# A change to a kernel

A Trainium2 kernel in raw Bass. Each change is traced through the code before it is run; then its result is given, and at the end why.

## The inputs

The reference program's inputs, by name, type and shape:

~~~text
x: float32 [12500, 64]
src: int32 [412500]
dst: int32 [412500]
edge_attr_32: float32 [412500, 32]
L0_gnn_W1: float32 [96, 128]
L0_gnn_b1: float32 [128]
L0_gnn_W2: float32 [128, 64]
L0_gnn_b2: float32 [64]
L0_gnn_W3: float32 [128, 128]
L0_gnn_b3: float32 [128]
L0_gnn_W4: float32 [128, 64]
L0_gnn_b4: float32 [64]
~~~

## The kernel

This version passes the check below. Parts that the changes do not touch are left out, as marked.

~~~python
from contextlib import ExitStack
import concourse.bass as bass
from concourse import mybir
F32 = mybir.dt.float32
BF16 = mybir.dt.bfloat16
I32 = mybir.dt.int32
ALU = mybir.AluOpType
ACT = mybir.ActivationFunctionType
AX = mybir.AxisListType
P = 128
N_NODES, F_X, F_E, HID, F_OUT = 12500, 64, 32, 128, 64
N_EDGES = 412500
EPS = 1e-5
TPG = 4
GROUP = TPG * P
GROUPS = -(-N_EDGES // GROUP)
BODY = 13
TURNS = GROUPS // BODY
PARTS = ((0, 7), (7, BODY))
WINDOW = 64
NODE_TILES = -(-N_NODES // P)
PAIRS = NODE_TILES // 2
PAIR = 2 * P
NODES_PAD = NODE_TILES * P
CHUNKS = 7
# ... lines 26 to 35 stand in the diff
    ctx = ExitStack()
    with ctx:
        def sb(name, shape, dt=F32):
            return ctx.enter_context(nc.sbuf_tensor(name, shape, dt))
        def pb(name, shape):
            return ctx.enter_context(nc.psum_tensor(name, shape, F32))
        def sem(name):
            return ctx.enter_context(nc.semaphore(name))
        agg = sb("agg", [P, 2, NODES_PAD + WINDOW])
        hT = sb("hT", [P, PAIRS, P])
        dst_rel = sb("dst_rel", [P, GROUPS * TPG])
        dst_int = dst_rel[:, :].bitcast(I32)
        base_i = sb("base_i", [1, GROUPS], I32)
        base_f = sb("base_f", [1, GROUPS])
        limit = sb("limit", [1, GROUPS])
        gat = sb("gat", [P, BODY, GROUP])
# ... lines 52 to 63 stand in the diff
        b2row = sb("b2row", [P, F_OUT])
        w3x = sb("w3x", [P, 2, HID])
        w3a = sb("w3a", [F_OUT, HID])
        w4s = sb("w4s", [P, F_OUT])
        b1b = sb("b1b", [P, HID])
        b4b = sb("b4b", [P, F_OUT])
# ... lines 70 to 75 stand in the diff
        iotaf = sb("iotaf", [P, WINDOW])
        viol = sb("viol", [P, 3])
        vsum = sb("vsum", [1, 1])
        flag = sb("flag", [1, 1], I32)
# ... lines 80 to 107 stand in the diff
        pad_zeroed = sem("pad_zeroed")
        pool_consts = sem("pool_consts")
        dve_consts = sem("dve_consts")
        iota_up = sem("iota_up")
        base_copied = sem("base_copied")
        base_spread = sem("base_spread")
        rel_ready = sem("rel_ready")
        limit_ready = sem("limit_ready")
        low_checked = sem("low_checked")
        all_checked = sem("all_checked")
# ... lines 118 to 124 stand in the diff
        ln_var = sem("ln_var")
        ln_std = sem("ln_std")
        ln_rstd = sem("ln_rstd")
        ln_scaled = sem("ln_scaled")
        h_turned = sem("h_turned")
# ... lines 130 to 137 stand in the diff
        gathered = [sem(f"gathered{s}") for s in range(BODY)]
        edge_mm = sem("edge_mm")
        summed = sem("summed")
        relued = sem("relued")
        selected = sem("selected")
        window_mm = sem("window_mm")
        accumulated = sem("accumulated")
        xpair_in = sem("xpair_in")
        cnt_clamped = sem("cnt_clamped")
        cnt_inverted = sem("cnt_inverted")
        w2_mm = sem("w2_mm")
        averaged = sem("averaged")
        w3_mm = sem("w3_mm")
        g_relued = sem("g_relued")
        w4_mm = sem("w4_mm")
        y_biased = sem("y_biased")
        y_ready = sem("y_ready")
        y_out = sem("y_out")
        gen_in = sem("gen_in")
        gen_gathered = sem("gen_gathered")
        gen_edge_mm = sem("gen_edge_mm")
        gen_dst_f = sem("gen_dst_f")
        gen_summed = sem("gen_summed")
        gen_relued = sem("gen_relued")
        gen_iota_up = sem("gen_iota_up")
        gen_selected = sem("gen_selected")
        gen_stepped = sem("gen_stepped")
        gen_mm = sem("gen_mm")
        gen_acc = sem("gen_acc")
        def done(i, s):
            return i * BODY + (BODY + s + 1)
        def user_before(s, bufs):
# ... lines 170 to 175 stand in the diff
            eng.wait_ge(flag_ready, 1)
            taken = eng.value_load(flag[0:1, 0:1])
            with eng.If(taken == 0):
                fast()
            with eng.Else():
                general()
# ... lines 182 to 193 stand in the diff
                             src_t[:, bass.ds(i * (BODY * TPG) + lo * TPG, (hi - lo) * TPG)])\
                  .then_inc(idx_in[h], 16)
# ... lines 196 to 211 stand in the diff
            sp.dma_start(b3c[:, :], b3.rearrange("(h a) -> h a", a=1)).then_inc(weights_in, 16)
            sp.wait_ge(pad_zeroed, 1)
# ... lines 214 to 233 stand in the diff
                    for h, (lo, hi) in enumerate(PARTS):
                        if pair is not None and h == 1:
                            node_store(pair)
                        for s in range(lo, hi):
                            sp.wait_ge(gathered[s], i * (16 * TPG) + 16 * TPG)
                        settle(sp)
                        sp.wait_ge(edge_mm, done(i, hi - 1))
                        load_part(i + 1, h)
                        if pair is not None and h == 0:
                            node_load(pair)
                with sp.Fori(0, LAG) as i:
# ... lines 245 to 254 stand in the diff
                    sp.dma_start(gen_dst_i, dst_t[:, bass.ds(k * TPG, TPG)]).then_inc(gen_in, 16)
                    sp.dma_start(edg[:, 0, :], edge_t[:, bass.ds(k * P, P)]).then_inc(gen_in, 16)
                with sp.Fori(0, PAIRS) as c:
                    node_load(c)
                    node_store(c)
# ... lines 260 to 268 stand in the diff
            pool.memset(b2row[:, :], 0.0).then_inc(pad_zeroed, 1)
            pool.memset(ident[:, :], 0.0).then_inc(pool_consts, 1)
            pool.iota(iotaf[:, :], [[1, WINDOW]], base=0, channel_multiplier=0,
                      allow_small_or_imprecise_dtypes=True).then_inc(pool_consts, 1)
            pool.iota(limit[:, :], [[PAIR, TURNS], [0, BODY]], base=-PAIR * (LAG - 1), channel_multiplier=0,
                      allow_small_or_imprecise_dtypes=True).then_inc(pool_consts, 1)
# ... lines 275 to 297 stand in the diff
                            if s == lo:
                                pool.wait_ge(idx_in[h], i * 16 + 16)
                        pool.wait_ge(window_mm, done(i, s - BODY))
                        settle(pool)
# ... lines 302 to 307 stand in the diff
                    pool.wait_ge(gen_in, k * 48 + 48)
                    settle(pool)
                    for j in range(TPG):
                        gather(0, j, gen_gathered)
# ... lines 312 to 329 stand in the diff
                   .then_inc(bias_in, 16)
            act.dma_start(b1b[:, :], b1.partition_broadcast(P)).then_inc(bias_in, 16)
# ... lines 332 to 362 stand in the diff
            act.wait_ge(weights_in, 16 * 12)
            def fast():
                def turn(i, pair):
                    for s in range(BODY):
                        act.wait_ge(summed, done(i, s))
                        nc.scalar.activation(gat[:, s, :], gat[:, s, :], ACT.Relu).then_inc(relued, 1)
                        if pair is not None and s == 5:
                            node_relu(pair)
                with act.Fori(0, LAG) as i:
                    turn(i, None)
                with act.Fori(0, EARLY_PAIRS) as c:
                    turn(c + LAG, c)
                for c in range(EARLY_PAIRS, PAIRS):
                    node_relu(c)
            def general():
                with act.Fori(0, GROUPS) as k:
                    act.wait_ge(gen_summed, k + 1)
                    nc.scalar.activation(gat[:, 0, :], gat[:, 0, :], ACT.Relu).then_inc(gen_relued, 1)
                with act.Fori(0, PAIRS) as c:
                    node_relu(c)
# ... lines 383 to 389 stand in the diff
                                      base_f[0:1, h * (GROUPS // 2):(h + 1) * (GROUPS // 2)],
                                      start=True, stop=True)
# ... lines 392 to 420 stand in the diff
                                        start=True, stop=True)
            def node_w2(c):
                cols = bass.ds(c * PAIR, PAIR)
                nc.tensor.matmul(s2_ps, w2s[:, :], agg[:, 0, cols], start=True, stop=False)
                nc.tensor.matmul(s2_ps, b2row[:, :], agg[:, 1, cols], start=False, stop=True).then_inc(w2_mm, 1)
            def node_w3(c):
                pe.wait_ge(averaged, c + 1)
                nc.tensor.matmul(g_ps, w3a[:, :], mean[:, :], start=True, stop=False)
                for q in range(2):
                    mm = nc.tensor.matmul(g_ps[:, q * P:(q + 1) * P], w3x[:, q, :],
                                          hT[:, bass.ds(c, 1), :].rearrange("p a n -> p (a n)"),
                                          start=False, stop=(q == 1))
                mm.then_inc(w3_mm, 1)
            def node_w4(c):
                pe.wait_ge(g_relued, c + 1)
                for q in range(2):
                    mm = nc.tensor.matmul(o_ps[:, q * F_OUT:(q + 1) * F_OUT], gact[:, q * P:(q + 1) * P],
                                          w4s[:, :], start=True, stop=True)
                mm.then_inc(w4_mm, 1)
            def fast():
                def window_sums(i, s):
                    pe.wait_ge(relued, done(i, s))
                    pe.wait_ge(selected, done(i, s))
                    pe.wait_ge(accumulated, done(i, user_before(s, 2)))
                    for j in range(TPG):
                        nc.tensor.matmul(wps[:, s % 2, 0:WINDOW], gat[:, s, j * P:(j + 1) * P], sel[:, s % 2, j, :],
                                         start=(j == 0), stop=(j == TPG - 1))
                    for j in range(TPG):
                        mm = nc.tensor.matmul(wps[:, s % 2, WINDOW:2 * WINDOW], onesb[:, :],
                                              sel[:, s % 2, j, :].bitcast(BF16)[:, 1::2],
                                              start=(j == 0), stop=(j == TPG - 1))
                    mm.then_inc(window_mm, 1)
                def turn(i, pair):
                    for s in range(BODY):
                        for h, (lo, hi) in enumerate(PARTS):
                            if s == lo:
                                pe.wait_ge(edg_in[h], i * 16 + 16)
# ... lines 458 to 461 left out
                        if pair is not None and s == 2:
                            pe.wait_ge(accumulated, done(i, -1))
                            node_w2(pair)
                        if pair is not None and s == 4:
                            node_w3(pair)
                        if pair is not None and s == 6:
                            node_w4(pair)
                    window_sums(i, BODY - 1)
                with pe.Fori(0, LAG) as i:
                    turn(i, None)
                with pe.Fori(0, EARLY_PAIRS) as c:
                    turn(c + LAG, c)
                pe.wait_ge(accumulated, done(TURNS, -1))
                for c in range(EARLY_PAIRS, PAIRS):
                    node_w2(c)
                    node_w3(c)
                    node_w4(c)
            def general():
                with pe.Fori(0, GROUPS) as k:
                    pe.wait_ge(gen_in, k * 48 + 48)
                    edge_products(0, 0).then_inc(gen_edge_mm, 1)
                    pe.wait_ge(gen_relued, k + 1)
                    settle(pe)
                    with pe.Fori(0, PAIRS) as b:
                        pe.wait_ge(gen_selected, k * PAIRS + b + 1)
                        for j in range(TPG):
                            nc.tensor.matmul(gen_ps[:, 0, :], gat[:, 0, j * P:(j + 1) * P], gen_sel[:, j, :],
                                             start=(j == 0), stop=(j == TPG - 1))
                        for j in range(TPG):
                            mm = nc.tensor.matmul(gen_ps[:, 1, :], onesb[:, :],
                                                  gen_sel[:, j, :].bitcast(BF16)[:, 1::2],
                                                  start=(j == 0), stop=(j == TPG - 1))
                        mm.then_inc(gen_mm, 1)
                pe.wait_ge(gen_acc, (GROUPS + 1) * PAIRS)
                with pe.Fori(0, PAIRS) as c:
                    node_w2(c)
                    node_w3(c)
                    node_w4(c)
# ... lines 500 to 505 stand in the diff
            nc.vector.memset(onesf[:, :], 1.0).then_inc(dve_consts, 1)
# ... lines 507 to 522 stand in the diff
                                               scalar=-1.0 / F_X, in1=v, op0=ALU.mult, op1=ALU.add)\
# ... lines 524 to 545 stand in the diff
                nc.vector.tensor_tensor(
                    dst_rel[:, half].rearrange("p (g j) -> p g j", j=TPG),
                    dst_int[:, half].rearrange("p (g j) -> p g j", j=TPG),
# ... lines 549 to 579 stand in the diff
                  .then_inc(cnt_clamped, 1)
                dve.wait_ge(cnt_clamped, c + 1)
                nc.vector.reciprocal(rcnt[:, :], rcnt[:, :]).then_inc(cnt_inverted, 1)
            def node_mean(c):
# ... lines 584 to 590 stand in the diff
                                        o_ps.rearrange("p (i f) -> p i f", f=F_OUT),
# ... lines 592 to 598 stand in the diff
                    rel = dst_rel[:, bass.ds(i * (BODY * TPG) + s * TPG, TPG)]
                    nc.vector.tensor_tensor(sel[:, s % 2, :, :],
                                            iota_ps.unsqueeze(1).to_broadcast([P, TPG, WINDOW]),
                                            rel.unsqueeze(2).to_broadcast([P, TPG, WINDOW]), ALU.is_equal)\
                      .then_inc(selected, 1)
                def add_sources(i, s):
                    dve.wait_ge(edge_mm, done(i, s))
                    dve.wait_ge(gathered[s], i * (16 * TPG) + 16 * TPG)
                    nc.vector.tensor_tensor(gat[:, s, :], mps[:, s % 2, :], gat[:, s, :], ALU.add).then_inc(summed, 1)
                def accumulate(i, s):
                    base = dve.value_load(base_i[0:1, bass.ds(i * BODY + s, 1)], min_val=0, max_val=NODES_PAD)
                    dve.wait_ge(window_mm, done(i, s))
                    dve.wait_ge(accumulated, done(i, s - 1))
                    window = agg[:, :, bass.ds(base, WINDOW)]
                    nc.vector.tensor_tensor(window,
                                            wps[:, s % 2, 0:2 * WINDOW].rearrange("p (c w) -> p c w", c=2),
                                            window, ALU.add).then_inc(accumulated, 1)
                def turn(i, pair):
                    for s in range(BODY):
                        select(i, s)
                        add_sources(i, s)
                        if s >= 1:
                            accumulate(i, s - 1)
                        if pair is not None and s == 1:
                            node_counts(pair)
                        if pair is not None and s == 3:
                            node_mean(pair)
                        if pair is not None and s == 7:
                            node_result(pair)
                    accumulate(i, BODY - 1)
                with dve.Fori(0, LAG) as i:
                    turn(i, None)
                with dve.Fori(0, EARLY_PAIRS) as c:
                    turn(c + LAG, c)
                dve.wait_ge(accumulated, done(TURNS, -1))
# ... lines 634 to 640 stand in the diff
                    dve.wait_ge(gen_in, k * 48 + 48)
                    nc.vector.tensor_copy(gen_dst, gen_dst_i).then_inc(gen_dst_f, 1)
                    dve.wait_ge(gen_edge_mm, k + 1)
                    dve.wait_ge(gen_gathered, k * (16 * TPG) + 16 * TPG)
                    nc.vector.tensor_tensor(gat[:, 0, :], mps[:, 0, :], gat[:, 0, :], ALU.add).then_inc(gen_summed, 1)
                    dve.wait_ge(gen_dst_f, k + 1)
# ... lines 647 to 658 stand in the diff
                with dve.Fori(0, PAIRS) as c:
                    node_counts(c)
                    node_mean(c)
                    node_result(c)
            path(dve, fast, general)
def kernel(x, src, dst, edge_attr_32, L0_gnn_W1, L0_gnn_b1, L0_gnn_W2, L0_gnn_b2, L0_gnn_W3, L0_gnn_b3,
           L0_gnn_W4, L0_gnn_b4):
    import numpy as np
    import concourse.bacc as bacc
    from concourse.bass_utils import run_bass_kernel_spmd
    x_pad = np.zeros((NODES_PAD, F_X), np.float32)
    x_pad[:N_NODES] = np.asarray(x)
    src_pad = np.zeros(GROUPS * GROUP, np.int32)
    src_pad[:N_EDGES] = np.asarray(src)
    dst_pad = np.full(GROUPS * GROUP, N_NODES, np.int32)
    dst_pad[:N_EDGES] = np.asarray(dst)
    edge_pad = np.zeros((GROUPS * GROUP, F_E), np.float32)
    edge_pad[:N_EDGES] = np.asarray(edge_attr_32)
    arrays = {
        "x_t": x_pad.reshape(NODE_TILES, P, F_X).transpose(1, 0, 2).reshape(P, NODE_TILES * F_X),
        "src_t": src_pad.reshape(GROUPS * TPG, P).T,
        "dst_t": dst_pad.reshape(GROUPS * TPG, P).T,
        "edge_t": edge_pad.reshape(GROUPS, TPG, P, F_E).transpose(1, 3, 0, 2).reshape(TPG * F_E, GROUPS * P),
        "w1": L0_gnn_W1, "b1": L0_gnn_b1, "w2": L0_gnn_W2, "b2": L0_gnn_b2,
        "w3": L0_gnn_W3, "b3": L0_gnn_b3, "w4": L0_gnn_W4, "b4": L0_gnn_b4,
    }
    arrays = {f"in_{name}": np.ascontiguousarray(a) for name, a in arrays.items()}
    nc = bacc.Bacc("TRN2", target_bir_lowering=False, num_devices=1)
    args = [nc.dram_tensor(name, a.shape, mybir.dt.from_np(a.dtype), kind="ExternalInput").ap()
            for name, a in arrays.items()]
    y = nc.dram_tensor("out_y", (P, NODE_TILES * F_OUT), F32, kind="ExternalOutput").ap()
    gnn_layer(nc, *args, y)
    r = run_bass_kernel_spmd(nc, [arrays], core_ids=[0])
    y_np = np.asarray(r.results[0]["out_y"])
    return np.ascontiguousarray(y_np.reshape(P, NODE_TILES, F_OUT).transpose(1, 0, 2).reshape(NODES_PAD, F_OUT)[:N_NODES])
~~~

## The check

Each version is built for the chip and then run in the instruction-level simulator with its race detector on. The run must end, and the outputs must be finite and agree with the reference within bounds. A version can fail by a data race, a semaphore race, a deadlock, NaN or inf, wrong values, a read of memory that it has not written, or a refusal by the build. The simulator fills memory that was never written with NaN and refuses most reads of bytes that still belong to an earlier tile. The race detector takes semaphore waits and drains, with what follows from them, as order. Queue order serves between TensorE's matmuls and transposes, except in the row-tile case below; on another engine it does not order a compute instruction's write after an earlier compute instruction's read, whatever the distance. It also counts as data races, when nothing orders them, two engines on one PSUM bank and 32-partition quadrant, reads included; two matmuls from different row tiles of one tiling mode into one bank and quadrant; and two Pool instructions in which different Q7 cores both read or both write the same 16 partitions, the cores being counted from each operand's start partition. A wait on an engine's compute instruction covers its earlier compute instructions. Most reads of SBUF or PSUM bytes last written under another tensor's name are refused, padding included.

## Change 1, to the kernel above

~~~diff
--- before.py
+++ after.py
@@ -26,10 +26,14 @@
 CPAIRS = PAIRS // CHUNKS
 CTILES = 2 * CPAIRS
 CCOLS = CTILES * F_X
-LAG = 15
+X_BUFS = 3
+PIECES = ((0, 2), (2, 4), (4, 6), (6, 7))
+TURNED = ((0, 4), (4, 7))
+HALVES = ((0, 8), (8, 14))
+LAG = 14
 EARLY_PAIRS = TURNS - LAG
 assert GROUPS == TURNS * BODY and NODE_TILES == 2 * PAIRS and PAIRS == CHUNKS * CPAIRS
-assert CHUNKS % 2 == 1
+assert PIECES[-1][1] == TURNED[-1][1] == CPAIRS and HALVES[-1][1] == CTILES
 def gnn_layer(nc, x_t, src_t, dst_t, edge_t, w1, b1, w2, b2, w3, b3, w4, b4, y_t):
     proj = nc.dram_tensor("projected_nodes", [NODES_PAD, HID], F32, kind="Internal").ap()
     proj_tiles = proj.rearrange("(i p) h -> p i h", p=P)
@@ -52,12 +56,11 @@
         edg = sb("edg", [P, BODY, P])
         idx = sb("idx", [P, BODY * TPG], I32)
         sel = sb("sel", [P, 2, TPG, WINDOW])
-        xin = sb("xin", [P, 2, CCOLS])
         sq = sb("sq", [P, CCOLS])
         lnsum = sb("lnsum", [P, CTILES])
         lnvar = sb("lnvar", [P, CTILES])
         lnstd = sb("lnstd", [P, CTILES])
-        lnrstd = sb("lnrstd", [P, CTILES])
+        lnrstd = sb("lnrstd", [P, 2, CTILES])
         w1x = sb("w1x", [P, 2 * HID])
         w1e = sb("w1e", [P, TPG, HID])
         w2s = sb("w2s", [P, F_OUT])
@@ -70,6 +73,7 @@
         b3c = sb("b3c", [P, 1])
         epsc = sb("epsc", [P, 1])
         windc = sb("windc", [P, 1])
+        zero = sb("zero", [P, 1])
         ident = sb("ident", [P, P])
         onesf = sb("onesf", [P, P])
         onesb = sb("onesb", [P, P], BF16)
@@ -80,28 +84,28 @@
         rcnt = sb("rcnt", [F_OUT, PAIR])
         mean = sb("mean", [F_OUT, PAIR])
         gact = sb("gact", [P, PAIR])
-        xpair = sb("xpair", [P, 2 * F_X])
+        xpair = sb("xpair", [P, 2, 2 * F_X])
         ypair = sb("ypair", [P, 2 * F_OUT])
         slots = gat[:, :, :].rearrange("p s n -> p (s n)")
         pout = slots[:, 0:2 * CTILES * HID].rearrange("p (b i h) -> p b i h", b=2, h=HID)
-        trash = slots[:, 2 * CTILES * HID:2 * CTILES * HID + GROUPS * TPG // 2].bitcast(BF16)
+        xin = slots[:, 2 * CTILES * HID:2 * CTILES * HID + X_BUFS * CCOLS].rearrange("p (b n) -> p b n", b=X_BUFS)
+        trash = edg[:, :, :].rearrange("p g e -> p (g e)").bitcast(BF16)[:, 0:GROUPS * TPG]
         gen_iota = slots[:, 1 * GROUP:1 * GROUP + PAIR]
         gen_sel = slots[:, 2 * GROUP:4 * GROUP].rearrange("p (j w) -> p j w", j=TPG)
         gen_dst = slots[:, 4 * GROUP:4 * GROUP + TPG]
         gen_dst_i = slots[:, 5 * GROUP:5 * GROUP + TPG].bitcast(I32)
-        mps = pb("mps", [P, 2, GROUP])
-        wps = pb("wps", [P, 2, 512])
-        ips = pb("ips", [P, 512])
-        nps = pb("nps", [P, 3, 512])
-        iota_ps = ips[:, 0:WINDOW]
-        s2_ps = nps[0:F_OUT, 0, 0:PAIR]
-        g_ps = nps[:, 1, 0:PAIR]
-        o_ps = nps[:, 2, 0:2 * F_OUT]
-        tps = mps[:, :, :].rearrange("p b (q n) -> p b q n", q=4)
-        ups = wps
-        base_ps = nps[:, 0:2, 0:GROUPS // 2]
-        viol_ps = nps[0:1, 2, 0:3]
-        gen_ps = wps[:, 0, :].rearrange("p (c n) -> p c n", c=2)
+        banks = pb("banks", [P, 8, 512])
+        mps = banks[:, 0:2, :]
+        wps = banks[:, 2:4, :]
+        iota_ps = banks[:, 4, 0:WINDOW]
+        s2_ps = banks[0:F_OUT, 5, 0:PAIR]
+        g_ps = banks[:, 6, 0:PAIR]
+        o_ps = banks[:, 7, 0:2 * F_OUT]
+        tps = banks[:, 0:2, :].rearrange("p b (q n) -> p b q n", n=P)
+        ups = [banks[:, k, :] for k in (2, 3, 5, 6)]
+        base_ps = banks[:, 5:7, 0:GROUPS // 2]
+        viol_ps = banks[0:1, 7, 0:3]
+        gen_ps = banks[:, 2, :].rearrange("p (c n) -> p c n", c=2)
         weights_in = sem("weights_in")
         bias_in = sem("bias_in")
         dst_in = sem("dst_in")
@@ -118,7 +122,7 @@
         viol_summed = sem("viol_summed")
         vsum_ready = sem("vsum_ready")
         flag_ready = sem("flag_ready")
-        x_in = [sem(f"x_in{b}") for b in range(2)]
+        x_in = [sem(f"x_in{b}") for b in range(X_BUFS)]
         ln_sum = sem("ln_sum")
         ln_centred = sem("ln_centred")
         ln_squared = sem("ln_squared")
@@ -130,8 +134,9 @@
         h_kept = sem("h_kept")
         projected = sem("projected")
         biased = sem("biased")
-        proj_out = [sem(f"proj_out{b}") for b in range(2)]
-        agg_zeroed = sem("agg_zeroed")
+        proj_out = [[sem(f"proj_out{b}{half}") for half in range(2)] for b in range(2)]
+        agg_zeroed_pool = sem("agg_zeroed_pool")
+        agg_zeroed_act = sem("agg_zeroed_act")
         settled = sem("settled")
         idx_in = [sem(f"idx_in{h}") for h in range(2)]
         edg_in = [sem(f"edg_in{h}") for h in range(2)]
@@ -170,6 +175,16 @@
             if s >= bufs:
                 return s - bufs
             return max(q for q in range(BODY) if q % bufs == s % bufs) - BODY
+        def table_written(eng):
+            for b in range(2):
+                for half in range(2):
+                    eng.wait_ge(proj_out[b][half], 16 * ((CHUNKS + 1 - b) // 2))
+        agg_flat = agg[:, :, :].rearrange("p c n -> p (c n)")
+        clear = agg_flat.shape[1] // (2 * CHUNKS)
+        assert clear * 2 * CHUNKS <= agg_flat.shape[1] < (clear + 1) * 2 * CHUNKS
+        def cleared(part):
+            lo = part * clear
+            return agg_flat[:, lo:lo + clear] if part < 2 * CHUNKS - 1 else agg_flat[:, lo:]
         def settle(eng):
             eng.sem_inc(settled, 1)
         def path(eng, fast, general):
@@ -182,12 +197,16 @@
         block = ctx.enter_context(nc.Block())
         @block.sync
         def _(sp):
-            def load_x(c, b):
-                sp.dma_start(xin[:, b, :], x_t[:, bass.ds(c * CCOLS, CCOLS)]).then_inc(x_in[b], 16)
-            def store_proj(c, b, pieces_before):
-                sp.wait_ge(biased, pieces_before + 4)
-                sp.dma_start(proj_tiles[:, bass.ds(c * CTILES, CTILES), :], pout[:, b, :, :])\
-                  .then_inc(proj_out[b], 16)
+            def load_x(c):
+                if c >= X_BUFS:
+                    sp.wait_ge(h_turned, 2 * (c - X_BUFS) + 2)
+                sp.dma_start(xin[:, c % X_BUFS, :], x_t[:, c * CCOLS:(c + 1) * CCOLS])\
+                  .then_inc(x_in[c % X_BUFS], 16)
+            def store_proj(c):
+                for half, (lo, hi) in enumerate(HALVES):
+                    sp.wait_ge(biased, 4 * c + 2 * half + 2)
+                    sp.dma_start(proj_tiles[:, c * CTILES + lo:c * CTILES + hi, :], pout[:, c % 2, lo:hi, :])\
+                      .then_inc(proj_out[c % 2][half], 16)
             def load_part(i, h):
                 lo, hi = PARTS[h]
                 sp.dma_start(idx[:, lo * TPG:hi * TPG],
@@ -196,16 +215,17 @@
                 sp.dma_start(edg[:, lo:hi, :].rearrange("p g e -> p (g e)"),
                              edge_t[:, bass.ds(i * (BODY * P) + lo * P, (hi - lo) * P)])\
                   .then_inc(edg_in[h], 16)
-            def node_load(c):
-                sp.dma_start(xpair[:, :], x_t[:, bass.ds(c * (2 * F_X), 2 * F_X)]).then_inc(xpair_in, 16)
+            def node_load(c, buf=0):
+                sp.dma_start(xpair[:, buf, :], x_t[:, bass.ds(c * (2 * F_X), 2 * F_X)]).then_inc(xpair_in, 16)
             def node_store(c):
                 sp.wait_ge(y_ready, c + 1)
                 sp.dma_start(y_t[:, bass.ds(c * (2 * F_OUT), 2 * F_OUT)], ypair[:, :]).then_inc(y_out, 16)
                 sp.wait_ge(y_out, c * 16 + 16)
                 settle(sp)
-            load_x(0, 0)
+            load_x(0)
+            load_x(1)
             sp.dma_start(dst_int, dst_t).then_inc(dst_in, 16)
-            load_x(1, 1)
+            load_x(2)
             sp.dma_start(w2s[:, :], w2).then_inc(weights_in, 16)
             sp.dma_start(w3a[:, :], w3[F_X:F_X + F_OUT, :]).then_inc(weights_in, 16)
             sp.dma_start(w4s[:, :], w4).then_inc(weights_in, 16)
@@ -214,20 +234,12 @@
             for j in range(TPG):
                 sp.dma_start(w1e[j * F_E:(j + 1) * F_E, j, :], w1[F_X:F_X + F_E, :]).then_inc(weights_in, 16)
             sp.dma_start(b4b[:, :], b4.partition_broadcast(P)).then_inc(weights_in, 16)
-            def next_chunk(c, b, load=True):
-                sp.wait_ge(h_turned, c * 2 + 2)
-                if load:
-                    load_x(c + 2, b)
-                store_proj(c, b, c * 4)
-            with sp.Fori(0, (CHUNKS - 3) // 2) as j:
-                next_chunk(j * 2, 0)
-                next_chunk(j * 2 + 1, 1)
-            next_chunk(CHUNKS - 3, 0)
-            next_chunk(CHUNKS - 2, 1, load=False)
-            store_proj(CHUNKS - 1, 0, (CHUNKS - 1) * 4)
-            sp.wait_ge(proj_out[0], 16 * ((CHUNKS + 1) // 2))
-            sp.wait_ge(proj_out[1], 16 * (CHUNKS // 2))
+            for c in range(CHUNKS):
+                if c + X_BUFS < CHUNKS:
+                    load_x(c + X_BUFS)
+                store_proj(c)
             def fast():
+                sp.wait_ge(all_checked, 1)
                 load_part(0, 0)
                 load_part(0, 1)
                 def turn(i, pair):
@@ -245,10 +257,14 @@
                     turn(i, None)
                 with sp.Fori(0, EARLY_PAIRS - 1) as c:
                     turn(c + LAG, c)
-                for c in range(EARLY_PAIRS - 1, PAIRS):
-                    node_load(c)
-                    node_store(c)
+                node_load(EARLY_PAIRS - 1)
+                for c in range(EARLY_PAIRS, PAIRS):
+                    node_load(c, 1)
+                    node_store(c - 1)
+                node_store(PAIRS - 1)
             def general():
+                sp.wait_ge(all_checked, 1)
+                table_written(sp)
                 with sp.Fori(0, GROUPS) as k:
                     sp.wait_ge(gen_acc, (k + 1) * PAIRS)
                     sp.dma_start(idx[:, 0:TPG], src_t[:, bass.ds(k * TPG, TPG)]).then_inc(gen_in, 16)
@@ -260,9 +276,6 @@
             path(sp, fast, general)
         @block.gpsimd
         def _(pool):
-            piece = agg[:, :, :].rearrange("p c n -> p (c n)")
-            zeros = 2 * (NODES_PAD + WINDOW) // (CHUNKS + 1)
-            assert zeros * (CHUNKS + 1) == 2 * (NODES_PAD + WINDOW)
             pool.memset(w1e[:, :, :], 0.0).then_inc(pad_zeroed, 1)
             pool.memset(w1x[:, :], 0.0).then_inc(pad_zeroed, 1)
             pool.memset(w3x[:, :, :], 0.0).then_inc(pad_zeroed, 1)
@@ -275,23 +288,22 @@
             pool.wait_ge(pool_consts, 3)
             pool.affine_select(out=ident[:, :], in_=ident[:, :], compare_op=ALU.not_equal, fill=1.0, base=0,
                                pattern=[[-1, P]], channel_multiplier=1).then_inc(pool_consts, 1)
-            pool.memset(piece[:, 0:zeros], 0.0).then_inc(agg_zeroed, 1)
-            def scale(c, b):
+            for c in range(CHUNKS):
+                if c < 2:
+                    pool.memset(cleared(2 * c), 0.0).then_inc(agg_zeroed_pool, 1)
                 pool.wait_ge(ln_rstd, c + 1)
-                v = xin[:, b, :].rearrange("p (i f) -> p i f", f=F_X)
-                pool.tensor_tensor(v, v, lnrstd[:, :].unsqueeze(2).to_broadcast([P, CTILES, F_X]), ALU.mult)\
+                v = xin[:, c % X_BUFS, :].rearrange("p (i f) -> p i f", f=F_X)
+                pool.tensor_tensor(v, v, lnrstd[:, c % 2, :].unsqueeze(2).to_broadcast([P, CTILES, F_X]), ALU.mult)\
                     .then_inc(ln_scaled, 1)
-                pool.memset(piece[:, bass.ds((c + 1) * zeros, zeros)], 0.0).then_inc(agg_zeroed, 1)
-            for c in range(CHUNKS):
-                scale(c, c % 2)
-            pool.wait_ge(proj_out[0], 16 * ((CHUNKS + 1) // 2))
-            pool.wait_ge(proj_out[1], 16 * (CHUNKS // 2))
+                if c >= 2:
+                    pool.memset(cleared(2 * c), 0.0).then_inc(agg_zeroed_pool, 1)
             def gather(s, j, signal):
                 pool.indirect_dma_start(
                     out=gat[:, s, j * P:(j + 1) * P], out_offset=None, in_=proj[:, :],
                     in_offset=bass.IndirectOffsetOnAxis(ap=idx[:, s * TPG + j:s * TPG + j + 1], axis=0))\
                     .then_inc(signal, 16)
             def fast():
+                table_written(pool)
                 with pool.Fori(0, TURNS) as i:
                     for s in range(BODY):
                         for h, (lo, hi) in enumerate(PARTS):
@@ -302,6 +314,7 @@
                         for j in range(TPG):
                             gather(s, j, gathered[s])
             def general():
+                table_written(pool)
                 pool.iota(gen_iota, [[1, PAIR]], base=0, channel_multiplier=0,
                           allow_small_or_imprecise_dtypes=True).then_inc(gen_iota_up, 1)
                 with pool.Fori(0, GROUPS) as k:
@@ -312,18 +325,20 @@
             path(pool, fast, general)
         @block.scalar
         def _(act):
-            def square(c, b):
+            def square(c):
                 act.wait_ge(ln_centred, c + 1)
-                nc.scalar.activation(sq[:, :], xin[:, b, :], ACT.Square).then_inc(ln_squared, 1)
+                if c >= 1:
+                    act.wait_ge(ln_var, c)
+                nc.scalar.activation(sq[:, :], xin[:, c % X_BUFS, :], ACT.Square).then_inc(ln_squared, 1)
             def std(c):
                 act.wait_ge(ln_var, c + 1)
                 nc.scalar.activation(lnstd[:, :], lnvar[:, :], ACT.Sqrt, bias=epsc[:, :], scale=1.0 / F_X)\
                   .then_inc(ln_std, 1)
-            def keep(c):
-                for t, (lo, hi) in enumerate(((0, 4), (4, CPAIRS))):
-                    act.wait_ge(h_turned, c * 2 + t + 1)
-                    nc.scalar.activation(hT[:, bass.ds(c * CPAIRS + lo, hi - lo), :], tps[:, t, 0:hi - lo, :],
-                                         ACT.Relu).then_inc(h_kept, 1)
+            def keep(c, t):
+                act.wait_ge(h_turned, 2 * c + t + 1)
+                lo, hi = TURNED[t]
+                nc.scalar.activation(hT[:, c * CPAIRS + lo:c * CPAIRS + hi, :], tps[:, t, 0:hi - lo, :], ACT.Relu)\
+                  .then_inc(h_kept, 1)
             act.wait_ge(pad_zeroed, 4)
             for q in range(2):
                 act.dma_start(w1x[q * F_X:(q + 1) * F_X, q * HID:(q + 1) * HID], w1[0:F_X, :])\
@@ -332,31 +347,31 @@
             for q in range(2):
                 act.dma_start(w3x[q * F_X:(q + 1) * F_X, q, :], w3[0:F_X, :]).then_inc(weights_in, 16)
             act.dma_start(b2row[0:1, :], b2.rearrange("(a n) -> a n", a=1)).then_inc(weights_in, 16)
-            act.wait_ge(dve_consts, 3)
-            square(0, 0)
+            act.wait_ge(dve_consts, 4)
+            square(0)
             std(0)
+            square(1)
+            std(1)
             act.wait_ge(rel_ready, 2)
             nc.scalar.activation(trash, dst_rel[:, :], ACT.Relu, scale=-1.0, accum_out=viol[:, 0:1])\
               .then_inc(low_checked, 1)
-            act.wait_ge(low_checked, 1)
-            nc.scalar.activation(trash, dst_rel[:, :], ACT.Relu, bias=windc[:, :], accum_out=viol[:, 1:2])\
-              .then_inc(all_checked, 1)
-            act.wait_ge(limit_ready, 1)
-            nc.scalar.activation(base_f[:, :], limit[:, :], ACT.Relu, accum_out=viol[0:1, 2:3])\
-              .then_inc(all_checked, 1)
-            square(1, 1)
-            keep(0)
-            std(1)
-            with act.Fori(0, (CHUNKS - 1) // 2 - 1) as j:
-                for b in range(2):
-                    c = j * 2 + b
-                    square(c + 2, b)
-                    keep(c + 1)
+            for c in range(CHUNKS):
+                if c + 2 < CHUNKS:
+                    square(c + 2)
+                keep(c, 0)
+                keep(c, 1)
+                if c + 2 < CHUNKS:
                     std(c + 2)
-            square(CHUNKS - 1, 0)
-            keep(CHUNKS - 2)
-            std(CHUNKS - 1)
-            keep(CHUNKS - 1)
+                if c == 0:
+                    act.wait_ge(low_checked, 1)
+                    nc.scalar.activation(trash, dst_rel[:, :], ACT.Relu, bias=windc[:, :], accum_out=viol[:, 1:2])\
+                      .then_inc(all_checked, 1)
+                    act.wait_ge(limit_ready, 1)
+                    nc.scalar.activation(base_f[:, :], limit[:, :], ACT.Relu, accum_out=viol[0:1, 2:3])\
+                      .then_inc(all_checked, 1)
+                part = cleared(2 * c + 1)
+                nc.scalar.activation(part, zero[:, :].to_broadcast([P, part.shape[1]]), ACT.Copy)\
+                  .then_inc(agg_zeroed_act, 1)
             def node_relu(c):
                 act.wait_ge(w3_mm, c + 1)
                 nc.scalar.activation(gact[:, :], g_ps, ACT.Relu, bias=b3c[:, :]).then_inc(g_relued, 1)
@@ -383,7 +398,7 @@
             path(act, fast, general)
         @block.tensor
         def _(pe):
-            pe.wait_ge(dve_consts, 3)
+            pe.wait_ge(dve_consts, 4)
             pe.wait_ge(base_copied, 2)
             for h in range(2):
                 mm = nc.tensor.matmul(base_ps[:, h, :], onesf[0:1, :],
@@ -392,29 +407,36 @@
             mm.then_inc(base_spread, 1)
             pe.wait_ge(pool_consts, 4)
             pe.wait_ge(bias_in, 48)
-            def project(c, b, first=False):
-                pe.wait_ge(ln_scaled, c + 1)
-                for t, (lo, hi) in enumerate(((0, 4), (4, CPAIRS))):
-                    if not first:
-                        pe.wait_ge(h_kept, c * 2 + (t - 1))
-                    for q in range(lo, hi):
-                        mm = nc.tensor.transpose(tps[:, t, q - lo, :], xin[:, b, q * P:(q + 1) * P], ident[:, :])
-                    mm.then_inc(h_turned, 1)
-                for u in range(4):
-                    pe.wait_ge(h_kept, c * 2 + (1 if u < 2 else 2))
-                    if not (first and u < 2):
-                        pe.wait_ge(biased, c * 4 + (u - 1))
-                    for q in range(2 * u, min(2 * u + 2, CPAIRS)):
-                        mm = nc.tensor.matmul(ups[:, u % 2, (q % 2) * PAIR:(q % 2 + 1) * PAIR],
-                                              hT[:, c * CPAIRS + q, :], w1x[:, :], start=True, stop=True)
-                    mm.then_inc(projected, 1)
-            project(0, 0, first=True)
-            for c in range(1, CHUNKS):
-                project(c, c % 2)
-            pe.wait_ge(all_checked, 2)
-            nc.tensor.matmul(viol_ps, onesf[:, 0:1], viol[:, :], start=True, stop=True).then_inc(viol_summed, 1)
+            pe.wait_ge(rel_ready, 2)
+            def project(c, u):
+                pe.wait_ge(h_kept, 2 * c + (1 if u < 2 else 2))
+                if c >= 1:
+                    pe.wait_ge(biased, 4 * (c - 1) + u + 1)
+                for k, q in enumerate(range(*PIECES[u])):
+                    mm = nc.tensor.matmul(ups[u][:, k * PAIR:(k + 1) * PAIR], hT[:, c * CPAIRS + q, :], w1x[:, :],
+                                          start=True, stop=True)
+                mm.then_inc(projected, 1)
+            def turn_over(c, t):
+                if t == 0:
+                    pe.wait_ge(ln_scaled, c + 1)
+                if c >= 1:
+                    pe.wait_ge(h_kept, 2 * (c - 1) + t + 1)
+                lo, hi = TURNED[t]
+                for q in range(lo, hi):
+                    mm = nc.tensor.transpose(tps[:, t, q - lo, :], xin[:, c % X_BUFS, q * P:(q + 1) * P], ident[:, :])
+                mm.then_inc(h_turned, 1)
+            for c in range(CHUNKS):
+                turn_over(c, 0)
+                turn_over(c, 1)
+                for u in range(len(PIECES)):
+                    project(c, u)
+                if c == 2:
+                    pe.wait_ge(all_checked, 2)
+                    nc.tensor.matmul(viol_ps, onesf[:, 0:1], viol[:, :], start=True, stop=True)\
+                      .then_inc(viol_summed, 1)
             pe.wait_ge(weights_in, 16 * 12)
-            pe.wait_ge(agg_zeroed, CHUNKS + 1)
+            pe.wait_ge(agg_zeroed_pool, CHUNKS)
+            pe.wait_ge(agg_zeroed_act, CHUNKS)
             pe.wait_ge(biased, 4 * CHUNKS)
             def edge_products(buf, s):
                 return nc.tensor.matmul(mps[:, buf, :], edg[:, s, :], w1e[:, :, :].rearrange("p j h -> p (j h)"),
@@ -500,6 +522,7 @@
             path(pe, fast, general)
         @block.vector
         def _(dve):
+            dve.sem_inc(gen_stepped, 1)
             for group_sem in (edge_mm, summed, relued, selected, window_mm, accumulated):
                 dve.sem_inc(group_sem, BODY)
             dve.sem_inc(gen_acc, PAIRS)
@@ -507,16 +530,13 @@
             nc.vector.memset(epsc[:, :], EPS).then_inc(dve_consts, 1)
             nc.vector.memset(windc[:, :], -float(WINDOW - 1)).then_inc(dve_consts, 1)
             nc.vector.memset(onesb[:, :], 1.0)
+            nc.vector.memset(zero[:, :], 0.0).then_inc(dve_consts, 1)
             nc.vector.memset(viol[:, :], 0.0).then_inc(dve_consts, 1)
-            dve.wait_ge(dst_in, 16)
-            first_dst = dst_int[0:1, 0:GROUPS * TPG:TPG]
-            nc.vector.tensor_copy(base_i[:, :], first_dst).then_inc(base_copied, 1)
-            nc.vector.tensor_copy(base_f[:, :], first_dst).then_inc(base_copied, 1)
-            dve.wait_ge(pool_consts, 3)
-            nc.vector.tensor_copy(iota_ps, iotaf[:, :]).then_inc(iota_up, 1)
-            def centre(c, b, occ):
-                v = xin[:, b, :].rearrange("p (i f) -> p i f", f=F_X)
-                dve.wait_ge(x_in[b], occ * 16 + 16)
+            def centre(c):
+                v = xin[:, c % X_BUFS, :].rearrange("p (i f) -> p i f", f=F_X)
+                dve.wait_ge(x_in[c % X_BUFS], 16 * (c // X_BUFS) + 16)
+                if c >= 1:
+                    dve.wait_ge(ln_centred, c)
                 nc.vector.tensor_reduce(lnsum[:, :], v, AX.X, ALU.add).then_inc(ln_sum, 1)
                 dve.wait_ge(ln_sum, c + 1)
                 nc.vector.scalar_tensor_tensor(out=v, in0=lnsum[:, :].unsqueeze(2).to_broadcast([P, CTILES, F_X]),
@@ -524,22 +544,34 @@
                   .then_inc(ln_centred, 1)
             def variance(c):
                 dve.wait_ge(ln_squared, c + 1)
+                if c >= 1:
+                    dve.wait_ge(ln_std, c)
                 nc.vector.tensor_reduce(lnvar[:, :], sq[:, :].rearrange("p (i f) -> p i f", f=F_X), AX.X, ALU.add)\
                   .then_inc(ln_var, 1)
-            def inverse(c, first=False):
+            def inverse(c):
                 dve.wait_ge(ln_std, c + 1)
-                if not first:
-                    dve.wait_ge(ln_scaled, c)
-                nc.vector.reciprocal(lnrstd[:, :], lnstd[:, :]).then_inc(ln_rstd, 1)
-            def bias(c, b, pieces):
-                for u in pieces:
-                    n = min(2, CPAIRS - 2 * u)
-                    dve.wait_ge(projected, c * 4 + (u + 1))
-                    nc.vector.tensor_tensor(
-                        pout[:, b, 4 * u:4 * u + 2 * n, :],
-                        ups[:, u % 2, 0:n * PAIR].rearrange("p (i h) -> p i h", h=HID),
-                        b1b[:, :].unsqueeze(1).to_broadcast([P, 2 * n, HID]), ALU.add).then_inc(biased, 1)
-            centre(0, 0, 0)
+                if c >= 2:
+                    dve.wait_ge(ln_scaled, c - 1)
+                nc.vector.reciprocal(lnrstd[:, c % 2, :], lnstd[:, :]).then_inc(ln_rstd, 1)
+            def bias(c, u):
+                lo, hi = PIECES[u]
+                dve.wait_ge(projected, 4 * c + u + 1)
+                if c >= 2 and u % 2 == 0:
+                    dve.wait_ge(proj_out[c % 2][u // 2], 16 * (c // 2))
+                nc.vector.tensor_tensor(
+                    pout[:, c % 2, 2 * lo:2 * hi, :],
+                    ups[u][:, 0:(hi - lo) * PAIR].rearrange("p (i h) -> p i h", h=HID),
+                    b1b[:, :].unsqueeze(1).to_broadcast([P, 2 * (hi - lo), HID]), ALU.add).then_inc(biased, 1)
+            centre(0)
+            centre(1)
+            variance(0)
+            inverse(0)
+            dve.wait_ge(dst_in, 16)
+            first_dst = dst_int[0:1, 0:GROUPS * TPG:TPG]
+            nc.vector.tensor_copy(base_f[:, :], first_dst).then_inc(base_copied, 1)
+            nc.vector.tensor_copy(base_i[:, :], first_dst).then_inc(base_copied, 1)
+            variance(1)
+            inverse(1)
             dve.wait_ge(base_spread, 1)
             for h in range(2):
                 half = slice(h * GROUPS * TPG // 2, (h + 1) * GROUPS * TPG // 2)
@@ -549,31 +581,28 @@
                     base_ps[:, h, :].unsqueeze(2).to_broadcast([P, GROUPS // 2, TPG]), ALU.subtract)\
                   .then_inc(rel_ready, 1)
             dve.wait_ge(base_copied, 2)
+            dve.wait_ge(pool_consts, 3)
             nc.vector.tensor_tensor(limit[:, :], limit[:, :], base_f[:, :], ALU.subtract).then_inc(limit_ready, 1)
-            variance(0)
-            inverse(0, first=True)
+            nc.vector.tensor_copy(iota_ps, iotaf[:, :]).then_inc(iota_up, 1)
             dve.wait_ge(bias_in, 48)
-            def step(c, b, occ, reuse):
-                centre(c + 1, 1 - b, occ)
-                if reuse is not None:
-                    dve.wait_ge(proj_out[b], reuse)
-                bias(c, b, (0, 1))
-                variance(c + 1)
-                bias(c, b, (2, 3))
-                inverse(c + 1)
-            dve.wait_ge(all_checked, 1)
-            step(0, 0, 0, None)
-            step(1, 1, 1, None)
-            with dve.Fori(1, (CHUNKS - 1) // 2) as j:
-                step(j * 2, 0, j, j * 16)
-                step(j * 2 + 1, 1, j + 1, j * 16)
-            dve.wait_ge(proj_out[0], 16 * (CHUNKS // 2))
-            bias(CHUNKS - 1, 0, (0, 1, 2, 3))
-            dve.wait_ge(viol_summed, 1)
-            nc.vector.tensor_reduce(vsum[:, :], viol_ps, AX.X, ALU.add).then_inc(vsum_ready, 1)
-            dve.wait_ge(vsum_ready, 1)
-            nc.vector.tensor_scalar(flag[:, :], vsum[:, :], 1.0, None, ALU.min).then_inc(flag_ready, 1)
-            dve.wait_ge(agg_zeroed, CHUNKS + 1)
+            for c in range(CHUNKS):
+                if c + 2 < CHUNKS:
+                    centre(c + 2)
+                bias(c, 0)
+                bias(c, 1)
+                if c + 2 < CHUNKS:
+                    variance(c + 2)
+                bias(c, 2)
+                bias(c, 3)
+                if c + 2 < CHUNKS:
+                    inverse(c + 2)
+                if c == 3:
+                    dve.wait_ge(viol_summed, 1)
+                    nc.vector.tensor_reduce(vsum[:, :], viol_ps, AX.X, ALU.add).then_inc(vsum_ready, 1)
+                    dve.wait_ge(vsum_ready, 1)
+                    nc.vector.tensor_scalar(flag[:, :], vsum[:, :], 1.0, None, ALU.min).then_inc(flag_ready, 1)
+            dve.wait_ge(agg_zeroed_pool, CHUNKS)
+            dve.wait_ge(agg_zeroed_act, CHUNKS)
             dve.wait_ge(iota_up, 1)
             def node_counts(c):
                 nc.vector.tensor_scalar(rcnt[:, :], agg[0:F_OUT, 1, bass.ds(c * PAIR, PAIR)], 1.0, None, ALU.max)\
@@ -584,7 +613,7 @@
                 dve.wait_ge(w2_mm, c + 1)
                 dve.wait_ge(cnt_inverted, c + 1)
                 nc.vector.tensor_tensor(mean[:, :], s2_ps, rcnt[:, :], ALU.mult).then_inc(averaged, 1)
-            def node_result(c):
+            def node_result(c, buf=0):
                 dve.wait_ge(w4_mm, c + 1)
                 dve.wait_ge(xpair_in, c * 16 + 16)
                 nc.vector.tensor_tensor(ypair[:, :].rearrange("p (i f) -> p i f", f=F_OUT),
@@ -592,7 +621,7 @@
                                         b4b[:, :].unsqueeze(1).to_broadcast([P, 2, F_OUT]), ALU.add)\
                   .then_inc(y_biased, 1)
                 dve.wait_ge(y_biased, c + 1)
-                nc.vector.tensor_tensor(ypair[:, :], ypair[:, :], xpair[:, :], ALU.add).then_inc(y_ready, 1)
+                nc.vector.tensor_tensor(ypair[:, :], ypair[:, :], xpair[:, buf, :], ALU.add).then_inc(y_ready, 1)
             def fast():
                 def select(i, s):
                     dve.wait_ge(window_mm, done(i, user_before(s, 2)))
@@ -634,7 +663,7 @@
                 for c in range(EARLY_PAIRS, PAIRS):
                     node_counts(c)
                     node_mean(c)
-                    node_result(c)
+                    node_result(c, 1)
             def general():
                 dve.wait_ge(gen_iota_up, 1)
                 with dve.Fori(0, GROUPS) as k:
@@ -647,12 +676,12 @@
                     settle(dve)
                     with dve.Fori(0, PAIRS) as b:
                         dve.wait_ge(gen_acc, k * PAIRS + b + PAIRS)
+                        dve.wait_ge(gen_stepped, k * PAIRS + b + 1)
                         nc.vector.tensor_tensor(gen_sel, gen_iota.unsqueeze(1).to_broadcast([P, TPG, PAIR]),
                                                 gen_dst.unsqueeze(2).to_broadcast([P, TPG, PAIR]), ALU.is_equal)\
                           .then_inc(gen_selected, 1)
+                        dve.wait_ge(gen_mm, k * PAIRS + b + 1)
                         nc.vector.tensor_scalar(gen_dst, gen_dst, -float(PAIR), None, ALU.add).then_inc(gen_stepped, 1)
-                        dve.wait_ge(gen_stepped, k * PAIRS + b + 1)
-                        dve.wait_ge(gen_mm, k * PAIRS + b + 1)
                         pair_sums = agg[:, :, bass.ds(b * PAIR, PAIR)]
                         nc.vector.tensor_tensor(pair_sums, gen_ps, pair_sums, ALU.add).then_inc(gen_acc, 1)
                 dve.wait_ge(gen_acc, (GROUPS + 1) * PAIRS)
~~~

### Trace

1. The hunks in order.
   - Constants: `LAG` 15→14, plus `X_BUFS`, `PIECES`, `TURNED`, `HALVES`.
   - SBUF: `xin` moves into `gat`, `trash` into `edg`; `lnrstd` and `xpair` get two buffers; `zero` is new.
   - PSUM: one tensor `banks`, with `ups` on banks 2, 3, 5, 6.
   - Semaphores: `x_in` ×3, `proj_out` 2×2, `agg_zeroed_pool` and `agg_zeroed_act`.
   - Helpers: `table_written`, `cleared`.
   - SP: unrolled loads and half stores; `all_checked` waits; a new tail for the node pairs.
   - Pool: scaling and half of the clears.
   - ACT: reordered squares, keeps and checks, and the other clears.
   - PE: `turn_over` and `project`; the violation sum at c=2.
   - DVE: reordered startup, flag at c=3, `node_result(c, buf)`, `gen_stepped` seeded, general loop reordered.

2. Sizes. NODE_TILES=98, PAIRS=49, CPAIRS=7, CTILES=14, CCOLS=896, GROUPS=806, TURNS=62, EARLY_PAIRS=48. `pout` takes 3584 elements of `slots` and `xin` 2688, ending at 6272 of 6656. `trash` takes 3224 of 3328 bf16 elements of `edg`. SBUF shrinks by 7168 bytes and grows by about 572. `clear`=25216//14=1801; 14·1801=25214, so the last part has 1803 and the assertion holds.

3. Can SP overwrite `trash` or Pool overwrite `xin` too early? `load_part` follows `sp.wait_ge(all_checked, 1)`, which is signalled by the second trash write, itself behind `low_checked`. The gathers follow `table_written(pool)`: proj_out[0] at 64, proj_out[1] at 48, matching four even and three odd chunks. Those stores follow all projections, hence all transposes of `xin`.

4. Layer-norm chain. c=0: centre, square, variance, std, inverse, scale. `square(1)` waits `ln_var` 1, so `sq` is free. `std(1)` waits `ln_var` 2, and `variance(1)` stands after `inverse(0)` on DVE, so `lnstd` is free. `inverse(2)` waits `ln_scaled` 1, so `lnrstd` slot 0 is free. `load_x(3)` waits `h_turned` 2, after the transposes of chunk 0. For c=6, `load_x(6)` waits 8, chunk 3's second half. These hold.

5. Does the startup lock? PE needs `base_copied` 2 and `rel_ready` 2, both given before the DVE loop. ACT's `rel_ready` wait depends on `base_spread`, which PE gives at once. ACT c=0 does `square(2)` after `centre(2)`, then keep; DVE `bias(0,0)` needs `projected` 1, after `h_kept` 1. `inverse(2)` needs std(2), after both keeps. At c=2 PE needs `all_checked` 2, given by ACT at c=0; DVE reads the sum at c=3. `bias(2,0)` waits proj_out[0][0] at 16, and SP stored chunk 0 without needing chunk 2. No cycle.

6. PSUM. `base_ps` is on banks 5 and 6, as are `ups[2:4]`; `pe.wait_ge(rel_ready, 2)` precedes any projection. `tps` slot t is reused after `h_kept` 2(c-1)+t+1, `ups[u]` after `biased` 4(c-1)+u+1. `viol_ps` is in bank 7, next used by `o_ps` behind `flag_ready`. `iota_ps` has bank 4 alone. The edge matmuls follow `biased` 28.

7. Constants. `dve_consts` gets onesf, epsc, windc, zero, viol; a wait for 4 reaches `zero`. `viol` is cleared on DVE before `rel_ready`. The clears on Pool (even parts) and ACT (odd parts) are disjoint, seven each, and both DVE and PE wait for both.

8. LAG=14. Pair c runs in turn c+14 and the limit's base uses the same LAG. At turn 61 the limit is 12288; with 33 edges per node the base is near 12303. If the base fell below the limit, the general path would be taken.

9. General loop. The first wait on `gen_stepped` needs 1, supplied by the `sem_inc`; later trips need one step more. The step waits `gen_mm`, which follows `gen_selected`, so the earlier read of `gen_dst` is over.

10. SP tail. SP's early loop covers pairs 0..46, turns 14..60. Then `node_load(47)` into buffer 0, `node_load(48, 1)`, `node_store(47)`, `node_store(48)`. Between the two loads there is no wait. Both increment `xpair_in` by 16, from 752 toward 768 and 784. Can the wait for pair 47 be met by the wrong increments? DVE's `dve.wait_ge(xpair_in, c * 16 + 16)` asks for 768 at c=47. Per the Trainium skill's page on DMA, each engine posts its own +1 and completion is not FIFO per issuing engine, so two DMAs in flight on one semaphore can fill an intermediate count together. Load 48's increments can supply part of those 16. DVE may then read `xpair[:, 0, :]` before load 47 has landed. No other DVE wait covers load 47: `w4_mm` 48 comes from PE, which never waits on SP here. This is a real ambiguous wait.

11. `ypair` in the same tail. Earlier, `node_load(c)` stood after `node_store(c-1)` and its `y_out` wait, so `xpair_in` also carried the order "store done before `ypair` is rewritten". Now load 48 is issued before store 47. `node_result(48, 1)` waits `w4_mm` 49 and `xpair_in` 784, neither of which follows `y_out` 768. Its write to `ypair` is unordered against the DMA reading `ypair` for pair 47. That is a data race too.

12. For pairs 0..46 in the loop, load c+1 comes after store c has waited `y_out`; one load is in flight. Load 47 also follows store 46. Only the last two pairs are exposed.

13. Two faults sit in the tail. The ambiguous `xpair_in` wait of pair 47 is met in turn 61, before pair 48 rewrites `ypair`. The likely first report is the semaphore race; if the checker takes the increments of one queue as ordered, the `ypair` data race follows. The startup rewrite looks sound.

Verdict before the run: it fails with a semaphore race (chance of passing: 6 in 100).

### Result

The version failed with a semaphore race.

~~~text
SemaphoreRace: DVE (I-2524) waits for semaphore $160 xpair_in >= 768, which can be met by SP (I-241) (incremented it to 768) and also by SP (I-242) (incremented it to 784): on hardware the wait may pass after either.
~~~

## Trying a fix

Step 10 found it: loads I-241 and I-242 are pairs 47 and 48, raising `xpair_in` to 768 and 784, and the wait for 768 is pair 47's. Buffer 1 needs its own semaphore. Step 11's `ypair` overwrite needs a `y_out` wait of 768 before pair 48's result.

~~~diff
--- before.py
+++ after.py
@@ -149,4 +149,5 @@
         accumulated = sem("accumulated")
         xpair_in = sem("xpair_in")
+        xlast_in = sem("xlast_in")
         cnt_clamped = sem("cnt_clamped")
         cnt_inverted = sem("cnt_inverted")
@@ -217,5 +218,6 @@
                   .then_inc(edg_in[h], 16)
             def node_load(c, buf=0):
-                sp.dma_start(xpair[:, buf, :], x_t[:, bass.ds(c * (2 * F_X), 2 * F_X)]).then_inc(xpair_in, 16)
+                sp.dma_start(xpair[:, buf, :], x_t[:, bass.ds(c * (2 * F_X), 2 * F_X)])\
+                  .then_inc(xlast_in if buf else xpair_in, 16)
             def node_store(c):
                 sp.wait_ge(y_ready, c + 1)
@@ -616,5 +618,9 @@
             def node_result(c, buf=0):
                 dve.wait_ge(w4_mm, c + 1)
-                dve.wait_ge(xpair_in, c * 16 + 16)
+                if buf:
+                    dve.wait_ge(xlast_in, (c - EARLY_PAIRS) * 16 + 16)
+                    dve.wait_ge(y_out, c * 16)
+                else:
+                    dve.wait_ge(xpair_in, c * 16 + 16)
                 nc.vector.tensor_tensor(ypair[:, :].rearrange("p (i f) -> p i f", f=F_OUT),
                                         o_ps.rearrange("p (i f) -> p i f", f=F_OUT),
~~~

Pair 47 alone can now raise `xpair_in` to 768, and pair 48 alone raises `xlast_in` to 16, so the early load into buffer 1 stays. The `y_out` wait orders the rewrite of `ypair` after store 47; store 48 follows `y_ready` 49, so it cannot meet that wait early. Store 47 needs only `y_ready` 48, so no cycle forms. One more semaphore is used. The remaining risk is a separate fault that the stop at this wait hid. Chance of passing: 88 in 100.

The patched version passed the check.

The run confirms the two waits together, in the simulator and not on a chip; no run tested the `y_out` hunk alone. The patch cures the fault and keeps both loads in flight. It gives up a rewrite of the single `ypair` during store 47, which is unsafe. "Buffer 1 needs its own semaphore" is too strong: an SP wait for 768 between the loads would also do, at the cost of their overlap.

## Why change 1 failed

By the Trainium skill's page on DMA, two DMAs in flight on one semaphore can together fill an intermediate count, so a wait for such a count does not show which load has landed. Before the change, `node_store(c)` with its `y_out` wait stood between consecutive loads, so one was in flight at a time.

A chip could give wrong values. The engines finish independently, so DVE could add stale partitions of `xpair[:, 0, :]`. How often that would happen is not run.

The trace in hindsight. The forecast before the first run was right. Step 10 decided it: its 752, 768 and 784 recount correctly, and the message names that wait and both increments.

Step 10 has one false aside, "PE, which never waits on SP here". In turn 61 PE runs `pe.wait_ge(edg_in[h], i * 16 + 16)`, and SP's DMAs give those increments. SP issued them before load 47, so they do not cover it.

Step 8's "near 12303" recounts as 406016/33 but rests on a guess about the edge order.

Step 11's second fault follows from the code and is in no message. The patched version closes it with `dve.wait_ge(y_out, c * 16)`.

To carry over. When a load is hoisted ahead of a store to prefetch into a second buffer, check whether that store's wait kept a single DMA in flight on the load's semaphore, and whether it also ordered the reuse of the store's source buffer.
